# A change to a kernel

A Trainium2 kernel in raw Bass. Each change is traced through the code before it is run; then its result is given, and at the end why.

## The inputs

From the reference program:

~~~python
kernel_name = 'mk_perceiver_d1_seqx_r8_1e314c'
~~~

The reference program's inputs, by name, type and shape:

~~~text
x: float32 [1, 128, 512]
ctx_4096: float32 [1, 2048, 512]
L0_xattn_Wq: float32 [512, 512]
L0_xattn_Wk: float32 [512, 128]
L0_xattn_Wv: float32 [512, 128]
L0_xattn_Wo: float32 [512, 512]
L0_attn_in_proj_w: float32 [18560, 512]
L0_attn_conv_w: float32 [10240, 1, 4]
L0_attn_conv_b: float32 [10240]
L0_attn_dt_bias: float32 [128]
L0_attn_D: float32 [128]
L0_attn_norm_w: float32 [8192]
L0_attn_out_proj_w: float32 [512, 8192]
L0_ffn_W_gate: float32 [512, 8]
L0_ffn_b_gate: float32 [8]
L0_ffn_W_e: float32 [8, 512, 512]
L0_ffn_b_e: float32 [8, 512]
~~~

## The kernel

This version passes the check below. Parts that the changes do not touch are left out, as marked.

~~~python
from contextlib import ExitStack
import concourse.bass as bass
from concourse import mybir
F32 = mybir.dt.float32
BF16 = mybir.dt.bfloat16
ALU = mybir.AluOpType
ACT = mybir.ActivationFunctionType
AX = mybir.AxisListType
P = 128
DM = 512
KC = DM // P
SK = 2048
HD = 16
KVH = 8
REP = 4
NKB = SK // P
KCOLS, QCOLS = SK, REP * P
SLOTS = 3
# ... lines 19 to 22 left out
NG = 8
GH = 16
GB = 8
HB = GB // 2
TAPS = 4
PADW = P + TAPS - 1
# ... lines 29 to 37 stand in the diff
        def sb(name, shape, dt=F32):
            return ctx.enter_context(nc.sbuf_tensor(name, shape, dt))
        def sem(name):
            return ctx.enter_context(nc.semaphore(name))
        res = sb("res", [P, DM])
        xn = sb("xn", [P, DM])
        xT = sb("xT", [P, KC, P])
        cst = sb("cst", [P, C_END])
        identb = sb("identb", [P, P], BF16)
        par = sb("par", [P, NG + 2, GB * NPAR])
        cpar = sb("cpar", [P, GB, NPAR])
        wdt = sb("wdt", [P, KC, P])
        wgate = sb("wgate", [P, KC, NE])
        dtb = sb("dtb", [P, P])
# ... lines 52 to 57 stand in the diff
        wg = sb("wg", [P, GB, KC, P])
        wo = sb("wo", [P, GB * DM])
        wc_v = wo[:, :].rearrange("p (b k f) -> p b k f", b=GB, k=KC)
        wo_v = wo[:, :].rearrange("p (b n) -> p b n", b=GB)
# ... lines 62 to 68 stand in the diff
        stats = small[:, 0:6]
        mean = small[:, 6:7]
        mv2 = small[:, 6:8]
        vareps = small[:, 8:9]
        rstd = small[:, 9:10]
        neghalf = small[:, 10:11]
# ... lines 75 to 79 left out
        mparts = small[:, 28:32].bitcast(BF16).rearrange("p (r c) -> p r c", c=2)
        rden = small[:, 32:64]
        lg = small[:, 64:72]
# ... lines 83 to 89 stand in the diff
                out.append(arena[:, at:at + n])
                at += n
            assert at <= arena.shape[1], (at, arena.shape)
            return out
        ctx_s, woa_s, pvs_s, pb_s = carve(A, [4 * KC * 512, KC * DM, KVH * 512, 8 * 512])
        ctxT = ctx_s.rearrange("p (t k n) -> p t k n", t=4, k=KC)
        woa = woa_s.rearrange("p (k n) -> p k n", k=KC)
        pvs = pvs_s.rearrange("p (h n) -> p h n", h=KVH)
        pb = pb_s.rearrange("p (b n) -> p b n", b=8)
        resid = pb_s[:, 0:KCOLS + QCOLS]
# ... lines 100 to 108 stand in the diff
        parts = sp_s.bitcast(BF16).rearrange("p (c n) -> p c n", c=3)
# ... lines 110 to 119 stand in the diff
        em = em_s.rearrange("p (c h n) -> p c h n", c=4, h=4)
        sg = sg_s.rearrange("p (b n) -> p b n", b=GB)
# ... lines 122 to 132 stand in the diff
        cmp2 = yg_s[:, 64:128].rearrange("p (e j) -> p e j", e=NE)
        ld_x, ld_cst, ld_wq, ld_wk, ld_wv, ld_woa = map(sem, ["ld_x", "ld_cst", "ld_wq", "ld_wk", "ld_wv", "ld_woa"])
# ... lines 135 to 140 stand in the diff
        ln_step, rstd_ready, xt_psum, xt_copied = map(sem, ["ln_step", "rstd_ready", "xt_psum", "xt_copied"])
        qk_psum, part1, residual, part2, part3 = map(sem, ["qk_psum", "part1", "residual", "part2", "part3"])
        v_psum, v_copied, vslot_ready = map(sem, ["v_psum", "v_copied", "vslot_ready"])
        row_scores, row_maxed, m_step, m_rows, m_copied = map(
            sem, ["row_scores", "row_maxed", "m_step", "m_rows", "m_copied"])
        scores, probs, pv_groups, pv_saved = map(sem, ["scores", "probs", "pv_groups", "pv_saved"])
        combined, comb_copied_a, comb_copied_v, otr, onorm, attn_psum, attn_added = map(
            sem, ["combined", "comb_copied_a", "comb_copied_v", "otr", "onorm", "attn_psum", "attn_added"])
# ... lines 149 to 167 stand in the diff
            for t in range(1, 4):
                sp.dma_start(ctxT[:, t], d["ctx"][t]).then_inc(ld_ctx[t], 16)
            sp.dma_start(wv, d["wv"]).then_inc(ld_wv, 16)
            def stack_parts(i):
                s = i % SLOTS
                rows = slice(HD * i, HD * i + HD)
                for n, (kp, qp) in enumerate(PAIRS):
                    to = slice(HD * n, HD * n + HD)
                    sp.dma_start(kq[to, s, 0:KCOLS], parts[rows, kp, 0:KCOLS]).then_inc(ld_kq[s], 16)
                    sp.dma_start(kq[to, s, KCOLS:], parts[rows, qp, KCOLS:]).then_inc(ld_kq[s], 16)
            sp.wait_ge(part2, 5)
            sp.wait_ge(part3, 5)
            stack_parts(0)
            stack_parts(1)
            sp.dma_start(par[:], d["par"]).then_inc(ld_par, 16)
            sp.dma_start(dtb[:], d["dtb"].to_broadcast([P, P])).then_inc(ld_par, 16)
            sp.dma_start(bgate[:], d["bgate"].to_broadcast([P, NE])).then_inc(ld_par, 16)
            sp.dma_start(woa, d["woa"]).then_inc(ld_woa, 16)
# ... lines 186 to 191 stand in the diff
                stack_parts(i)
                if i == SLOTS:
                    sp.dma_start(wc_v, d["wbc"][1]).then_inc(ld_wo, 16)
                if i == SLOTS + 1:
                    sp.dma_start(wx[:], d["wx"][0]).then_inc(ld_wx, 16)
            sp.wait_ge(attn_psum, 1)
            sp.dma_start(be_s, d["be"].to_broadcast([P, NE * DM])).then_inc(ld_be, 16)
            sp.wait_ge(proj_psum, 2)
# ... lines 200 to 217 stand in the diff
            reload(0, first=True)
            with sp.Fori(1, NG - 1) as g:
                reload(g)
            reload(NG - 1, last=True)
            sp.wait_ge(e_added, NE)
            sp.dma_start(d["out"], res[:]).then_inc(stored, 16)
            sp.wait_ge(stored, 16)
        @block.gpsimd
# ... lines 226 to 240 stand in the diff
            pool.wait_ge(v_copied, 4)
            for i in range(SLOTS):
                v_slot(i, i)
            for i in range(SLOTS, KVH):
                pool.wait_ge(pv_groups, 4 * (i - SLOTS) + 4)
                v_slot(i, i % SLOTS)
            rstd_of(1)
            def conv_params(n):
                pool.tensor_copy(cpar[:], par[:, bass.ds(n, 1), :].rearrange("p o (b c) -> p (o b) c", c=NPAR)
                                 ).then_inc(cpar_set, 1)
            pool.wait_ge(ld_par, 48)
            conv_params(0)
# ... lines 253 to 265 stand in the diff
                    pool.wait_ge(sqs_ready, g)
# ... lines 267 to 294 stand in the diff
                group(g)
            group(NG - 1, last=True)
            norm_weight(NG - 1)
            group_rstd(NG - 1)
# ... lines 299 to 314 stand in the diff
            for t in range(4):
# ... lines 316 to 341 stand in the diff
            act.wait_ge(dt_step, 2)
            act.activation(ez, nz, ACT.Exp).then_inc(dt_act, 1)
            act.wait_ge(dt_step, 3)
            act.activation(lnz, ez1, ACT.Ln).then_inc(dt_act, 1)
            def evacuate(n, banks, first=False):
                for h in range(2):
# ... lines 348 to 350 left out
                    act.activation(pre[:, HB * h:HB * h + HB, TAPS - 1:],
                                   ps[:, banks + h, :].rearrange("p (b n) -> p b n", b=HB),
                                   ACT.Copy).then_inc(pre_ready, 1)
# ... lines 354 to 362 left out
            def square(g):
                act.wait_ge(yg_ready, g * 2 + 2)
                act.activation(xd, yg, ACT.Square).then_inc(sq_done, 1)
            def group(g, first=False):
                if not first:
# ... lines 368 to 379 stand in the diff
                    act.wait_ge(gate_psum, g * 2 + h + 1)
                    act.activation(sg[:, HB * h:HB * h + HB],
                                   ps[:, 2 + h, :].rearrange("p (b n) -> p b n", b=HB),
                                   ACT.Silu).then_inc(sg_done, 1)
# ... lines 384 to 387 left out
            def expert(e, s, first=False):
# ... lines 389 to 391 left out
                act.activation(re_[:, s], te[:, s], ACT.Relu,
                               scale=wsel[:, bass.ds(e, 1)]).then_inc(r_ready, 1)
# ... lines 394 to 400 left out
        def _(dve):
            def layer_norm(n):
                dve.bn_stats(stats, res[:]).then_inc(ln_step, 1)
                dve.wait_ge(ln_step, n * 4 + 1)
                dve.bn_aggr(mv2, stats).then_inc(ln_step, 1)
                dve.wait_ge(ln_step, n * 4 + 2)
                dve.tensor_scalar(vareps, small[:, 7:8], EPS, None, ALU.add).then_inc(ln_step, 1)
                dve.wait_ge(rstd_ready, n + 1)
                dve.tensor_scalar(xn[:], res[:], mean, rstd, ALU.subtract, ALU.mult).then_inc(ln_step, 1)
            def take_transposed(n, bank):
                dve.wait_ge(xt_psum, n + 1)
                dve.tensor_copy(xT[:], ps[:, bank, :].rearrange("p (k n) -> p k n", k=KC)).then_inc(xt_copied, 1)
            dve.wait_ge(ld_x, 16)
            layer_norm(0)
# ... lines 415 to 431 stand in the diff
            third_part(4)
            def maxima(i, first=False):
                for c in range(8):
# ... lines 435 to 445 left out
                dve.tensor_tensor(mparts[:, :, 1], nm, mparts[:, :, 0], ALU.subtract).then_inc(m_step, 1)
# ... lines 447 to 450 left out
            dve.tensor_copy(csb[:, 1], ps[:, 1, :]).then_inc(comb_copied_v, 1)
# ... lines 452 to 457 left out
            for f in range(2):
                dve.tensor_tensor(
# ... lines 460 to 462 left out
                    .to_broadcast([P, REP, 4, HD]), ALU.mult).then_inc(onorm, 1)
            take_transposed(1, 4)
            dve.wait_ge(attn_psum, 1)
            dve.tensor_tensor(res[:], ps[:, 5, :], res[:], ALU.add).then_inc(attn_added, 1)
# ... lines 467 to 470 left out
            def step(n):
                dve.wait_ge(dt_step, n)
            dve.wait_ge(dt_psum, 1)
            dve.wait_ge(ld_par, 48)
            dve.tensor_tensor(z, ps[:, 7, 0:P], dtb[:], ALU.add).then_inc(dt_step, 1)
            step(1)
            dve.scalar_tensor_tensor(nz, z, -1.0, z, ALU.mult, ALU.min).then_inc(dt_step, 1)
            dve.wait_ge(dt_act, 1)
            dve.tensor_scalar(ez1, ez, 1.0, None, ALU.add).then_inc(dt_step, 1)
            step(3)
            dve.tensor_scalar(dz, ez1, -1.0, 1e-30, ALU.add, ALU.max).then_inc(dt_step, 1)
            step(4)
            dve.reciprocal(rz, dz).then_inc(dt_step, 1)
            step(5)
            dve.tensor_tensor(rz, rz, ez, ALU.mult).then_inc(dt_step, 1)
            step(6)
            dve.wait_ge(dt_act, 2)
            dve.tensor_tensor(rz, rz, lnz, ALU.mult).then_inc(dt_step, 1)
            step(7)
            dve.scalar_tensor_tensor(dt[:], z, 0.0, rz, ALU.max, ALU.add).then_inc(dt_step, 1)
            step(8)
            dve.tensor_scalar(dt[:], dt[:], DT_MIN, DT_MAX, ALU.max, ALU.min).then_inc(dt_step, 1)
            step(9)
            dve.tensor_tensor(dA[:], dt[:], acoef, ALU.mult).then_inc(dt_step, 1)
            def conv(n, h):
                dve.wait_ge(pre_ready, n * 2 + h + 1)
                for k in reversed(range(TAPS)):
                    for b in range(HB * h, HB * h + HB):
                        done = n * 32 + 16 * h + HB * (TAPS - 1 - k) + b - HB * h
                        if k == TAPS - 1:
                            dve.tensor_scalar(xs[:, b], pre[:, b, k:k + P], cpar[:, b, k:k + 1],
                                              cpar[:, b, 4:5], ALU.mult, ALU.add).then_inc(conv_step, 1)
                        else:
# ... lines 504 to 511 stand in the diff
                    conv(n, h)
            def masked_cb():
                for h in range(2):
                    dve.wait_ge(cb_psum, h + 1)
                    dve.tensor_tensor(cbm[:, 4 * h:4 * h + 4],
                                      ps[:, 4 + h, :].rearrange("p (g n) -> p g n", g=4),
                                      tri.unsqueeze(1).to_broadcast([P, 4, P]), ALU.mult).then_inc(cb_ready, 1)
            def gated(g, first=False):
# ... lines 520 to 526 stand in the diff
                                      ps[:, 4 + h, :].rearrange("p (b n) -> p b n", b=HB),
                                      xd[:, HB * h:HB * h + HB], ALU.add).then_inc(u_done, 1)
                dve.wait_ge(sg_done, g * 2 + 2)
                for h in range(2):
                    dve.wait_ge(u_done, g * 2 + h + 1)
                    dve.tensor_tensor(yg[:, HB * h:HB * h + HB], yg[:, HB * h:HB * h + HB],
                                      sg[:, HB * h:HB * h + HB], ALU.mult).then_inc(yg_ready, 1)
# ... lines 534 to 538 left out
            def group_variance(g):
                dve.wait_ge(ss_psum, g + 1)
                dve.tensor_scalar(gvar, ps[:, 7, 0:1], 1.0 / GROUP, EPS, ALU.mult, ALU.add).then_inc(gvar_ready, 1)
            def add_group(g):
                dve.wait_ge(grstd_ready, g + 1)
                dve.wait_ge(o_psum, g + 1)
                dve.scalar_tensor_tensor(res[:], ps[:, 6, :], grstd, res[:], ALU.mult, ALU.add).then_inc(o_added, 1)
            def group(g, first=False, second=False):
# ... lines 547 to 557 left out
                if first:
                    masked_cb()
                    dve.wait_ge(cb_ready, 2)
# ... lines 561 to 593 left out
            dve.tensor_tensor(cmp2, cmp2, lower, ALU.mult).then_inc(gate_step, 1)
# ... lines 595 to 599 left out
            dve.tensor_scalar(wsel, rank, 1.5, 0.5, ALU.is_lt, ALU.mult).then_inc(gate_step, 1)
# ... lines 601 to 606 left out
            def add_expert(e, s, first=False):
# ... lines 608 to 610 left out
                dve.tensor_tensor(res[:], res[:], re_[:, s], ALU.add).then_inc(e_added, 1)
# ... lines 612 to 621 left out
        def _(pe):
            def transpose_xn(n, src, bank):
# ... lines 624 to 629 stand in the diff
            pe.wait_ge(xt_copied, 1)
            pe.wait_ge(ld_wq, 16)
            for r in range(REP):
                for k in range(KC):
# ... lines 634 to 654 stand in the diff
                r, half = c // 2, c % 2
                for j in range(2):
                    at = 1024 * half + 512 * j
# ... lines 658 to 664 stand in the diff
                                     start=True, stop=True, tile_position=(0, KROWS))
                last.then_inc(m_rows, 1)
            def columns(i, s, b, first=False):
                if b == 0:
                    pe.wait_ge(m_copied, i + 1)
                if not (first and b < 2):
# ... lines 671 to 718 stand in the diff
                for j in range(4):
                    last = pe.matmul(ps[32 * j:32 * j + 32, f, :], comb, pvs[:, 4 * f + j],
# ... lines 721 to 734 left out
            pe.wait_ge(ln_step, 8)
# ... lines 736 to 741 left out
            def project(w, banks, done):
                for b in range(GB):
                    for k in range(KC):
                        last = pe.matmul(ps[:, banks + b // HB, P * (b % HB):P * (b % HB) + P],
                                         w[:, b, k], xT[:, k], start=k == 0, stop=k == KC - 1)
                    if b % HB == HB - 1:
                        last.then_inc(done, 1)
            pe.wait_ge(ld_wg, 16)
# ... lines 750 to 765 stand in the diff
                    pe.wait_ge(pre_ready, 2)
                else:
# ... lines 768 to 773 stand in the diff
                                         start=True, stop=True)
                        if n % 4 == 3:
                            last.then_inc(cb_psum, 1)
                    pe.wait_ge(cb_ready, 2)
# ... lines 778 to 799 stand in the diff
                    for o in range(2):
                        h = 2 * b + o
                        last = pe.matmul(ps[64 * o:64 * o + 64, 4 + b // HB, P * (b % HB):P * (b % HB) + P],
                                         xdt[:, h], em[:, h // 4, h % 4], start=True, stop=True,
# ... lines 804 to 811 left out
            pe.wait_ge(ln_step, 12)
# ... lines 813 to 817 left out
            pe.wait_ge(ld_we, 16 * NE)
# ... lines 819 to 829 left out
                    expert(pair * 2 + u, u)
def kernel(x, ctx_4096, L0_xattn_Wq, L0_xattn_Wk, L0_xattn_Wv, L0_xattn_Wo, L0_attn_in_proj_w,
# ... lines 832 to 837 stand in the diff
    inter = NG * GROUP
    a = {}
    def by_partition(w):
        return w.reshape(KC, P, w.shape[-1]).transpose(1, 0, 2)
    i = np.arange(P)
# ... lines 843 to 854 stand in the diff
    a["wq"] = by_partition(wq)
    a["wk"] = by_partition(np.asarray(L0_xattn_Wk))
    a["wv"] = by_partition(np.asarray(L0_xattn_Wv))
    a["woa"] = by_partition(np.asarray(L0_xattn_Wo))
# ... lines 859 to 877 left out
    a["be"] = np.asarray(L0_ffn_b_e).reshape(1, NE * DM)
    nc = bacc.Bacc("TRN2", target_bir_lowering=False, num_devices=1)
    arrays, d = {}, {}
    for name, v in a.items():
# ... lines 882 to 887 stand in the diff
    return r.results[0]["out"]
~~~

## The check

Each version is built for the chip and then run in the instruction-level simulator with its race detector on. The run must end, and the outputs must be finite and agree with the reference within bounds. A version can fail by a data race, a semaphore race, a deadlock, NaN or inf, wrong values, a read of memory that it has not written, or a refusal by the build. The simulator fills memory that was never written with NaN and refuses most reads of bytes that still belong to an earlier tile.

## Change 1, to the kernel above

~~~diff
--- before.py
+++ after.py
@@ -29,9 +29,10 @@
 GROUP = GB * P
 NPAR = 8
 DT_MIN, DT_MAX = 0.001, 100.0
+CPARTS = 3
 NE = 8
 EPS = 1e-5
-C_ID, C_TRI, C_SEG, C_A, C_COMB, C_LT, C_END = 0, 128, 256, 384, 512, 544, 608
+C_ID, C_TRI, C_A, C_COMB, C_LT, C_END = 0, 128, 256, 384, 416, 480
 def build(nc, d):
     ctx = ExitStack()
     with ctx:
@@ -52,6 +53,8 @@
         bgate = sb("bgate", [P, NE])
         dt = sb("dt", [P, P])
         dA = sb("dA", [P, P])
+        csl = sb("csl", [P, P], BF16)
+        csr = sb("csr", [P, GH * P], BF16)
         sqs = sb("sqs", [P, P])
         small = sb("small", [P, 160])
         wx = sb("wx", [P, GB, KC, P])
@@ -62,7 +65,6 @@
         ps = ctx.enter_context(nc.psum_tensor("ps", [P, 8, 512], F32))
         ident = cst[:, C_ID:C_ID + P]
         tri = cst[:, C_TRI:C_TRI + P]
-        segm = cst[:, C_SEG:C_SEG + P]
         acoef = cst[:, C_A:C_A + P]
         comb = cst[:, C_COMB:C_COMB + 32]
         lower = cst[:, C_LT:C_LT + NE * NE].rearrange("p (e j) -> p e j", e=NE)
@@ -83,7 +85,7 @@
         rank = small[:, 72:80]
         wsel = small[:, 80:88]
         A = sb("arena_a", [P, 20480])
-        B = sb("arena_b", [P, 15360])
+        B = sb("arena_b", [P, 14336])
         def carve(arena, sizes):
             at, out = 0, []
             for n in sizes:
@@ -100,9 +102,9 @@
         we_s, be_s = carve(A, [NE * KC * DM, NE * DM])
         we = we_s.rearrange("p (e k n) -> p e k n", e=NE, k=KC)
         be = be_s.rearrange("p (e n) -> p e n", e=NE)
-        (wq_s, wk_s, wv_s, sp_s, kq_s, va_s, vw_s, cs_s) = carve(
+        (wq_s, wk_s, wv_s, sp_s, kq_s, va_s, vw_s) = carve(
             B, [KC * DM, KC * P, KC * P, 3 * (KCOLS + QCOLS) // 2, SLOTS * (KCOLS + QCOLS) // 2,
-                NKB * P, SLOTS * NKB * 32, 2 * 512])
+                NKB * P, SLOTS * NKB * 32])
         wq = wq_s.rearrange("p (k n) -> p k n", k=KC)
         wk = wk_s.rearrange("p (k n) -> p k n", k=KC)
         wv = wv_s.rearrange("p (k n) -> p k n", k=KC)
@@ -110,10 +112,10 @@
         kq = kq_s.bitcast(BF16).rearrange("p (s n) -> p s n", s=SLOTS)
         vall = va_s.rearrange("p (b h c) -> p b h c", b=NKB, h=KVH)
         vw = vw_s.rearrange("p (s b c) -> p s b c", s=SLOTS, b=NKB)
-        csb = cs_s.rearrange("p (f n) -> p f n", f=2)
-        otok = wq_s[:, 0:DM]
-        (pre_s, xs_s, xdt_s, em_s, sg_s, xd_s, yg_s, yw_s, sv_s, bt_s, ct_s, cb_s) = carve(
-            B, [GB * PADW, 1024, 1024, 2048, 1024, 1024, 1024, 1024, 1024, 1024, 1024, 1024])
+        csb = wq_s[:, 0:2 * 512].rearrange("p (f n) -> p f n", f=2)
+        otok = wq_s[:, 1024:1024 + DM]
+        (pre_s, xs_s, xdt_s, em_s, sg_s, xd_s, yg_s, yw_s, bt_s, ct_s, cb_s) = carve(
+            B, [GB * PADW, 1024, 1024, 2048, 1024, 1024, 1024, 1024, 1024, 1024, 1024])
         pre = pre_s.rearrange("p (b n) -> p b n", b=GB)
         xs = xs_s.rearrange("p (b n) -> p b n", b=GB)
         xdt = xdt_s.rearrange("p (h n) -> p h n", h=GH)
@@ -122,11 +124,12 @@
         xd = xd_s.rearrange("p (b n) -> p b n", b=GB)
         yg = yg_s.rearrange("p (b n) -> p b n", b=GB)
         yw = yw_s.rearrange("p (b n) -> p b n", b=GB)
-        sv = sv_s.rearrange("p (c h n) -> p c h n", c=2, h=4)
         bt = bt_s.rearrange("p (g n) -> p g n", g=NG)
         ct = ct_s.rearrange("p (g n) -> p g n", g=NG)
         cbm = cb_s.rearrange("p (g n) -> p g n", g=NG)
         z, nz, ez, ez1, lnz, dz, rz = (em_s[:, n * P:(n + 1) * P] for n in range(7))
+        csres = em_s[:, 7 * P:8 * P]
+        csparts = em_s[:, 8 * P:8 * P + CPARTS * P // 2].bitcast(BF16).rearrange("p (c n) -> p c n", c=CPARTS)
         te = xs_s.rearrange("p (b n) -> p b n", b=2)
         re_ = xdt_s.rearrange("p (b n) -> p b n", b=2)
         cmp1 = yg_s[:, 0:64].rearrange("p (e j) -> p e j", e=NE)
@@ -135,6 +138,7 @@
         ld_ctx = [sem(f"ld_ctx{t}") for t in range(4)]
         ld_par, ld_wdt, ld_wx, ld_wg, ld_wo, ld_we, ld_be = map(
             sem, ["ld_par", "ld_wdt", "ld_wx", "ld_wg", "ld_wo", "ld_we", "ld_be"])
+        cs_stored, ld_cs, ld_csconst = sem("cs_stored"), sem("ld_cs"), sem("ld_csconst")
         ld_kq = [sem(f"ld_kq{s}") for s in range(SLOTS)]
         stored = sem("stored")
         const_set, ident_set = sem("const_set"), sem("ident_set")
@@ -149,19 +153,19 @@
         dt_psum, dt_step, dt_act = map(sem, ["dt_psum", "dt_step", "dt_act"])
         proj_psum, pre_ready, conv_step, silu_done, cpar_set = map(
             sem, ["proj_psum", "pre_ready", "conv_step", "silu_done", "cpar_set"])
-        cb_psum, cb_ready, sv_ready, seg_psum, decay_done, em_ready = map(
-            sem, ["cb_psum", "cb_ready", "sv_ready", "seg_psum", "decay_done", "em_ready"])
+        cb_psum, cb_ready, cs_psum, cs_step, seg_psum, clamped, decay_done, em_ready = map(
+            sem, ["cb_psum", "cb_ready", "cs_psum", "cs_step", "seg_psum", "clamped", "decay_done", "em_ready"])
         xtok_psum, xdt_ready, xd_ready, gate_psum, sg_done, y_psum, u_done, yg_ready = map(
             sem, ["xtok_psum", "xdt_ready", "xd_ready", "gate_psum", "sg_done", "y_psum", "u_done", "yg_ready"])
         sq_done, sqs_ready, ss_psum, gvar_ready, grstd_ready, yw_ready, o_psum, o_added = map(
             sem, ["sq_done", "sqs_ready", "ss_psum", "gvar_ready", "grstd_ready", "yw_ready", "o_psum", "o_added"])
         lg_psum, gate_step, e_psum, t_ready, r_ready, e_added = map(
             sem, ["lg_psum", "gate_step", "e_psum", "t_ready", "r_ready", "e_added"])
+        chunks = [(slice(0, 512), 0), (slice(KCOLS, KCOLS + QCOLS), 7)]
+        chunks += [(slice(512 * n, 512 * n + 512), n) for n in range(1, 4)]
         block = ctx.enter_context(nc.Block())
         @block.sync
         def _(sp):
-            sp.dma_start(res[:], d["x"]).then_inc(ld_x, 16)
-            sp.dma_start(cst[:], d["cst"]).then_inc(ld_cst, 16)
             sp.dma_start(wk, d["wk"]).then_inc(ld_wk, 16)
             sp.dma_start(ctxT[:, 0], d["ctx"][0]).then_inc(ld_ctx[0], 16)
             sp.dma_start(wq, d["wq"]).then_inc(ld_wq, 16)
@@ -186,6 +190,8 @@
             stack_parts(2)
             sp.dma_start(wdt[:], d["wdt"]).then_inc(ld_wdt, 16)
             sp.dma_start(wgate[:], d["wgate"]).then_inc(ld_wdt, 16)
+            sp.dma_start(csl[:], d["csl"]).then_inc(ld_csconst, 16)
+            sp.dma_start(csr[:], d["csr"]).then_inc(ld_csconst, 16)
             sp.dma_start(wg[:], d["wbc"][0]).then_inc(ld_wg, 16)
             for i in range(SLOTS, KVH):
                 sp.wait_ge(scores, NKB * (i - 2))
@@ -200,18 +206,32 @@
             sp.dma_start(wg[:], d["wg"][0]).then_inc(ld_wg, 16)
             sp.wait_ge(proj_psum, 4)
             sp.dma_start(wo_v, d["wout"][0]).then_inc(ld_wo, 16)
+            def stack_cs(g):
+                sp.dma_start(csl[CPARTS:CPARTS + GH * CPARTS, :],
+                             d["cs"][bass.ds(g * GH, GH)].rearrange("h c n -> (h c) n")).then_inc(ld_cs, 16)
+                sp.dma_start(csr[0:CPARTS, :].rearrange("c (h n) -> c h n", h=GH),
+                             d["cs"][bass.ds(g * GH, GH)].rearrange("h c n -> c h n")).then_inc(ld_cs, 16)
+            sp.wait_ge(cs_step, 4)
+            sp.dma_start(d["cs"], csparts).then_inc(cs_stored, 16)
+            sp.wait_ge(cs_stored, 16)
+            sp.wait_ge(ld_csconst, 32)
+            stack_cs(0)
+            def load_expert(e):
+                sp.dma_start(we[:, bass.ds(e, 1)].rearrange("p o k n -> p (o k) n"),
+                             d["we"][bass.ds(e, 1)].rearrange("o p k n -> (o p) k n")).then_inc(ld_we, 16)
             def reload(g, first=False, last=False):
                 if not last:
                     sp.wait_ge(proj_psum, g * 2 + 6)
                     sp.dma_start(wx[:], d["wx"][bass.ds(g + 1, 1)].rearrange("o p b k f -> (o p) b k f")
                                  ).then_inc(ld_wx, 16)
-                sp.dma_start(we[:, bass.ds(g, 1)].rearrange("p o k n -> p (o k) n"),
-                             d["we"][bass.ds(g, 1)].rearrange("o p k n -> (o p) k n")).then_inc(ld_we, 16)
+                load_expert(g)
                 if not first:
                     sp.wait_ge(o_psum, g)
                     sp.dma_start(wo_v, d["wout"][bass.ds(g, 1)].rearrange("o p b n -> (o p) b n")
                                  ).then_inc(ld_wo, 16)
                 if not last:
+                    sp.wait_ge(seg_psum, g * 4 + 4)
+                    stack_cs(g + 1)
                     sp.wait_ge(gate_psum, g * 2 + 2)
                     sp.dma_start(wg[:], d["wg"][bass.ds(g + 1, 1)].rearrange("o p b k f -> (o p) b k f")
                                  ).then_inc(ld_wg, 16)
@@ -226,15 +246,15 @@
         def _(pool):
             fills = [(neghalf, -0.5), (ones1, 1.0), (vw[:, :, :, HD:32], 1.0)]
             fills += [(kq[KROWS:KROWS + MROWS, s, 0:KCOLS], 1.0) for s in range(SLOTS)]
+            def rstd_of(n):
+                pool.wait_ge(ln_step, n * 4 + 3)
+                pool.tensor_tensor(rstd, vareps, neghalf, ALU.pow).then_inc(rstd_ready, 1)
             for n, (what, value) in enumerate(fills):
                 if n:
                     pool.wait_ge(const_set, n)
+                if n == 1:
+                    rstd_of(0)
                 pool.memset(what, value).then_inc(const_set, 1)
-            def rstd_of(n):
-                pool.wait_ge(ln_step, n * 4 + 3)
-                pool.tensor_tensor(rstd, vareps, neghalf, ALU.pow).then_inc(rstd_ready, 1)
-            pool.wait_ge(const_set, 6)
-            rstd_of(0)
             def v_slot(i, s):
                 pool.tensor_copy(vw[:, s, :, 0:HD],
 vall[:, :, i, :]).then_inc(vslot_ready, 1)
@@ -253,13 +273,6 @@
             for n in (1, 2):
                 pool.wait_ge(conv_step, n * 32)
                 conv_params(n)
-            def masked_dA(g, c, wait):
-                if wait:
-                    pool.wait_ge(seg_psum, g * 4 + c - 1)
-                pool.tensor_tensor(
-                    sv[:, c % 2], tri.unsqueeze(1).to_broadcast([P, 4, P]),
-                    dA[:, bass.ds(g * GH + c * 4, 4)].unsqueeze(2).to_broadcast([P, 4, P]),
-                    ALU.mult).then_inc(sv_ready, 1)
             def skip_term(g, first=False):
                 pool.wait_ge(silu_done, g * 2 + 6)
                 if not first:
@@ -267,28 +280,27 @@
                 dcol = par[:, bass.ds(g + 2, 1), :].rearrange("p o (b c) -> p (o b) c", c=NPAR)[:, :, 5:6]
                 pool.tensor_tensor(xd, xs, dcol.to_broadcast([P, GB, P]), ALU.mult).then_inc(xd_ready, 1)
             def norm_weight(g, first=False):
-                pool.wait_ge(yg_ready, g * 2 + 2)
                 if not first:
                     pool.wait_ge(o_psum, g)
-                wcol = par[:, bass.ds(g + 2, 1), :].rearrange("p o (b c) -> p (o b) c", c=NPAR)[:, :, 6:7]
-                pool.tensor_tensor(yw, yg, wcol.to_broadcast([P, GB, P]), ALU.mult).then_inc(yw_ready, 1)
+                for h in range(2):
+                    pool.wait_ge(yg_ready, g * 2 + h + 1)
+                    wcol = par[:, bass.ds(g + 2, 1), HB * NPAR * h:HB * NPAR * (h + 1)].rearrange(
+                        "p o (b c) -> p (o b) c", c=NPAR)[:, :, 6:7]
+                    at = slice(HB * h, HB * h + HB)
+                    pool.tensor_tensor(yw[:, at], yg[:, at], wcol.to_broadcast([P, HB, P]),
+                                       ALU.mult).then_inc(yw_ready, 1)
             def group_rstd(g):
                 pool.wait_ge(gvar_ready, g + 1)
                 pool.tensor_tensor(grstd, gvar, neghalf, ALU.pow).then_inc(grstd_ready, 1)
             def group(g, first=False, last=False):
                 if not first:
                     norm_weight(g - 1, first=isinstance(g, int) and g == 1)
-                for c in (0, 1):
-                    masked_dA(g, c, wait=not first)
                 if not first:
                     group_rstd(g - 1)
-                for c in (2, 3):
-                    masked_dA(g, c, wait=True)
                 skip_term(g, first)
                 if not last:
                     pool.wait_ge(conv_step, g * 32 + 96)
                     conv_params(g + 3)
-            pool.wait_ge(dt_step, 10)
             group(0, first=True)
             group(1)
             with pool.Fori(2, NG - 1) as g:
@@ -299,16 +311,14 @@
             rstd_of(2)
         @block.scalar
         def _(act):
-            def chunk(n):
-                return slice(KCOLS, KCOLS + QCOLS) if n == 0 else slice(512 * (n - 1), n * 512)
-            def bank(n):
-                return 7 if n == 0 else n - 1
+            act.dma_start(res[:], d["x"]).then_inc(ld_x, 16)
+            act.dma_start(cst[:], d["cst"]).then_inc(ld_cst, 16)
             def second_part(n):
                 act.wait_ge(residual, n + 1)
-                act.activation(parts[:, 1, chunk(n)], resid[:, chunk(n)], ACT.Copy).then_inc(part2, 1)
+                act.activation(parts[:, 1, chunks[n][0]], resid[:, chunks[n][0]], ACT.Copy).then_inc(part2, 1)
             for n in range(5):
                 act.wait_ge(qk_psum, n + 1)
-                act.activation(parts[:, 0, chunk(n)], ps[:, bank(n), :], ACT.Copy).then_inc(part1, 1)
+                act.activation(parts[:, 0, chunks[n][0]], ps[:, chunks[n][1], :], ACT.Copy).then_inc(part1, 1)
                 if n:
                     second_part(n - 1)
             second_part(4)
@@ -316,26 +326,30 @@
                 act.wait_ge(v_psum, t + 1)
                 act.activation(vall[:, t * 4:t * 4 + 4], ps[:, 4 + t % 2, :].rearrange(
                     "p (b h c) -> p b h c", b=4, h=KVH), ACT.Copy).then_inc(v_copied, 1)
-            def attend(i, s, first=False):
+            def take_maxima(i, s):
                 act.wait_ge(m_rows, i + 1)
                 act.activation(kq[KROWS:KROWS + MROWS, s, KCOLS:], ps[KROWS:KROWS + MROWS, 7, :],
                                ACT.Copy).then_inc(m_copied, 1)
+            def save_pv(i):
+                act.wait_ge(pv_groups, i * 4 + 4)
+                act.activation(pvs[:, bass.ds(i, 1)].rearrange("p o n -> p (o n)"), ps[:, 6, :],
+                               ACT.Copy).then_inc(pv_saved, 1)
+            def attend(i, s, first=False, last=False):
                 for b in range(NKB):
-                    if b == 4 and not first:
+                    if b == 2 and not first:
                         save_pv(i - 1)
+                    if b == NKB - 1 and not last:
+                        take_maxima(i + 1, (s + 1) % SLOTS)
                     act.wait_ge(scores, i * NKB + b + 1)
                     if not first or b >= 8:
                         act.wait_ge(pv_groups, i * 4 + b // 4 - 1)
                     act.activation(pb[:, b % 8], ps[:, 4 + b % 2, :], ACT.Exp, scale=SCALE).then_inc(probs, 1)
-            def save_pv(i):
-                act.wait_ge(pv_groups, i * 4 + 4)
-                act.activation(pvs[:, bass.ds(i, 1)].rearrange("p o n -> p (o n)"), ps[:, 6, :],
-                               ACT.Copy).then_inc(pv_saved, 1)
+            take_maxima(0, 0)
             attend(0, 0, first=True)
             with act.Fori(0, 2) as t:
                 for u in range(3):
                     attend(t * 3 + (1 + u), (1 + u) % SLOTS)
-            attend(KVH - 1, (KVH - 1) % 3)
+            attend(KVH - 1, (KVH - 1) % SLOTS, last=True)
             save_pv(KVH - 1)
             act.wait_ge(combined, 1)
             act.activation(csb[:, 0], ps[:, 0, :], ACT.Copy).then_inc(comb_copied_a, 1)
@@ -368,12 +382,17 @@
                     square(g - 1)
                 evacuate(g + 2, 0)
                 silu(g + 2, xs)
-                if not first:
+                if first:
+                    act.wait_ge(cs_stored, 16)
+                else:
                     act.wait_ge(y_psum, g * 2)
                 for c in range(4):
                     act.wait_ge(seg_psum, g * 4 + c + 1)
                     act.activation(em[:, c], ps[:, 4 + c % 2, :].rearrange("p (h n) -> p h n", h=4),
-                                   ACT.Exp).then_inc(decay_done, 1)
+                                   ACT.Relu, scale=-1.0).then_inc(clamped, 1)
+                for c in range(4):
+                    act.wait_ge(clamped, g * 4 + c + 1)
+                    act.activation(em[:, c], em[:, c], ACT.Exp, scale=-1.0).then_inc(decay_done, 1)
                 if not first:
                     act.wait_ge(yg_ready, g * 2)
                 for h in range(2):
@@ -415,17 +434,13 @@
             dve.wait_ge(ld_cst, 16)
             dve.tensor_copy(identb[:], ident).then_inc(ident_set, 1)
             take_transposed(0, 6)
-            def chunk(n):
-                return slice(KCOLS, KCOLS + QCOLS) if n == 0 else slice(512 * (n - 1), n * 512)
-            def bank(n):
-                return 7 if n == 0 else n - 1
             def third_part(n):
                 dve.wait_ge(part2, n + 1)
-                dve.tensor_tensor(parts[:, 2, chunk(n)], resid[:, chunk(n)], parts[:, 1, chunk(n)],
+                dve.tensor_tensor(parts[:, 2, chunks[n][0]], resid[:, chunks[n][0]], parts[:, 1, chunks[n][0]],
                                   ALU.subtract).then_inc(part3, 1)
             for n in range(5):
                 dve.wait_ge(part1, n + 1)
-                dve.tensor_tensor(resid[:, chunk(n)], ps[:, bank(n), :], parts[:, 0, chunk(n)],
+                dve.tensor_tensor(resid[:, chunks[n][0]], ps[:, chunks[n][1], :], parts[:, 0, chunks[n][0]],
                                   ALU.subtract).then_inc(residual, 1)
                 if n:
                     third_part(n - 1)
@@ -504,8 +519,19 @@
                             dve.wait_ge(conv_step, done - HB + 1)
                             dve.scalar_tensor_tensor(xs[:, b], pre[:, b, k:k + P], cpar[:, b, k:k + 1],
                                                      xs[:, b], ALU.mult, ALU.add).then_inc(conv_step, 1)
+            def cs_parts():
+                dve.wait_ge(cs_psum, 1)
+                dve.tensor_copy(csparts[:, 0], ps[:, 7, P:2 * P]).then_inc(cs_step, 1)
+                dve.wait_ge(cs_step, 1)
+                dve.tensor_tensor(csres, ps[:, 7, P:2 * P], csparts[:, 0], ALU.subtract).then_inc(cs_step, 1)
+                dve.wait_ge(cs_step, 2)
+                dve.tensor_copy(csparts[:, 1], csres).then_inc(cs_step, 1)
+                dve.wait_ge(cs_step, 3)
+                dve.tensor_tensor(csparts[:, 2], csres, csparts[:, 1], ALU.subtract).then_inc(cs_step, 1)
             for n in (0, 1):
                 dve.wait_ge(cpar_set, n + 1)
+                if n:
+                    cs_parts()
                 if n:
                     dve.wait_ge(silu_done, 2)
                 for h in range(2):
@@ -520,7 +546,7 @@
                 dve.wait_ge(xd_ready, g + 1)
                 if not first:
                     dve.wait_ge(sq_done, g)
-                    dve.wait_ge(yw_ready, g)
+                    dve.wait_ge(yw_ready, g * 2)
                 for h in range(2):
                     dve.wait_ge(y_psum, g * 2 + h + 1)
                     dve.tensor_tensor(yg[:, HB * h:HB * h + HB],
@@ -624,6 +650,13 @@
                 for k in range(KC):
                     last = pe.transpose(ps[:, bank, P * k:P * k + P], src[:, P * k:P * k + P], ident)
                 last.then_inc(xt_psum, 1)
+            def project_k(t):
+                pe.wait_ge(ld_ctx[t], 16)
+                for k in range(KC):
+                    last = pe.matmul(ps[:, t, :], wk[:, k], ctxT[:, t, k], start=k == 0, stop=k == KC - 1)
+                last.then_inc(qk_psum, 1)
+            pe.wait_ge(ld_wk, 16)
+            project_k(0)
             pe.wait_ge(ld_cst, 16)
             pe.wait_ge(ln_step, 4)
             transpose_xn(0, xn, 6)
@@ -634,21 +667,19 @@
                     last = pe.matmul(ps[:, 7, P * r:P * r + P], wq[:, k, P * r:P * r + P], xT[:, k],
                                      start=k == 0, stop=k == KC - 1)
             last.then_inc(qk_psum, 1)
-            pe.wait_ge(ld_wk, 16)
-            for t in range(4):
-                pe.wait_ge(ld_ctx[t], 16)
+            for t in range(1, 4):
+                project_k(t)
+            pe.wait_ge(ld_wv, 16)
+            def project_v(t, b):
+                if b == 0 and t >= 2:
+                    pe.wait_ge(v_copied, t - 1)
                 for k in range(KC):
-                    last = pe.matmul(ps[:, t, :], wk[:, k], ctxT[:, t, k], start=k == 0, stop=k == KC - 1)
-                last.then_inc(qk_psum, 1)
-            pe.wait_ge(ld_wv, 16)
-            for t in range(4):
-                if t >= 2:
-                    pe.wait_ge(v_copied, t - 1)
-                for b in range(4):
-                    for k in range(KC):
-                        last = pe.matmul(ps[:, 4 + t % 2, P * b:P * b + P], ctxT[:, t, k, P * b:P * b + P],
-                                         wv[:, k], start=k == 0, stop=k == KC - 1)
-                last.then_inc(v_psum, 1)
+                    last = pe.matmul(ps[:, 4 + t % 2, P * b:P * b + P], ctxT[:, t, k, P * b:P * b + P],
+                                     wv[:, k], start=k == 0, stop=k == KC - 1)
+                if b == 3:
+                    last.then_inc(v_psum, 1)
+            for n in range(8):
+                project_v(n // 4, n % 4)
             def rows(i, s, c, first=False):
                 if not first:
                     pe.wait_ge(row_maxed, i * 8 + c - 1)
@@ -658,7 +689,7 @@
                     last = pe.matmul(ps[:, 2 * (c % 2) + j, :], kq[0:KROWS, s, KCOLS + P * r:KCOLS + P * r + P],
                                      kq[0:KROWS, s, at:at + 512], start=True, stop=True)
                 last.then_inc(row_scores, 1)
-            def maxima_to_rows(i, s):
+            def maxima_to_rows(i):
                 pe.wait_ge(m_step, i * 3 + 3)
                 for r in range(REP):
                     last = pe.matmul(ps[KROWS:KROWS + MROWS, 7, P * r:P * r + P], mparts[:, r], identb[:],
@@ -671,48 +702,57 @@
                     pe.wait_ge(probs, i * NKB + b - 1)
                 pe.matmul(ps[:, 4 + b % 2, :], kq[0:KROWS + MROWS, s, P * b:P * b + P],
                           kq[0:KROWS + MROWS, s, KCOLS:], start=True, stop=True).then_inc(scores, 1)
-            def product(i, s, grp, first=False):
+            def product(i, s, grp):
                 pe.wait_ge(probs, i * NKB + 4 * grp + 4)
                 if grp == 0:
                     pe.wait_ge(vslot_ready, i + 1)
-                    if not first:
-                        pe.wait_ge(pv_saved, i)
                 for j in range(4):
                     last = pe.matmul(ps[32 * j:32 * j + 32, 6, :], vw[:, s, 4 * grp + j], pb[:, (4 * grp + j) % 8],
                                      start=grp == 0, stop=grp == 3, tile_position=(0, 32 * j))
                 last.then_inc(pv_groups, 1)
+            def quarter(i, s, grp, turns=None, ahead=True, maxima=True):
+                n, c = (i + 1, 2 * grp + 2) if grp < 3 else (i + 2, 0)
+                slot = (s + (1 if grp < 3 else 2)) % SLOTS
+                first = isinstance(i, int) and i == 0
+                columns(i, s, 4 * grp, first)
+                columns(i, s, 4 * grp + 1, first)
+                if grp:
+                    product(i, s, grp - 1)
+                elif not first:
+                    product(i - 1, (s + 2) % SLOTS, 3)
+                columns(i, s, 4 * grp + 2, first)
+                columns(i, s, 4 * grp + 3, first)
+                if ahead:
+                    if grp == 3:
+                        pe.wait_ge(ld_kq[slot], turns)
+                    rows(n, slot, c)
+                if grp == 3 and maxima:
+                    maxima_to_rows(i + 1)
+                if ahead:
+                    rows(n, slot, c + 1)
             pe.wait_ge(const_set, 6)
             pe.wait_ge(part3, 5)
             pe.wait_ge(ld_kq[0], 192)
             for c in range(8):
                 rows(0, 0, c, first=c < 2)
+                project_v(2 + c // 4, c % 4)
+            pe.wait_ge(ld_kq[1], 192)
+            rows(1, 1, 0)
+            rows(1, 1, 1)
             pe.wait_ge(ident_set, 1)
+            maxima_to_rows(0)
             pe.wait_ge(v_copied, 4)
-            def stage(i, s, t=None, u=None, **kw):
-                n = (s + 1) % SLOTS
-                turns = (u + 2) // SLOTS + 1 if t is not None else (i + 1) // SLOTS + 1
-                def ahead(c):
-                    if kw.get("last"):
-                        return
-                    if c == 0:
-                        pe.wait_ge(ld_kq[n], 192 * turns if t is None else t * 192 + 192 * turns)
-                    rows(i + 1, n, c)
-                first = kw.get("first", False)
-                ahead(0)
-                if not first:
-                    product(i - 1, (s + 2) % SLOTS, 3, first=False)
-                maxima_to_rows(i, s)
-                for b in range(NKB):
-                    columns(i, s, b, first)
-                    if b % 2 == 1 and (b + 1) // 2 <= 7:
-                        ahead((b + 1) // 2)
-                    if b in (5, 9, 13):
-                        product(i, s, (b - 5) // 4, first)
-            stage(0, 0, first=True)
+            quarter(0, 0, 0)
             with pe.Fori(0, 2) as t:
                 for u in range(3):
-                    stage(t * 3 + (1 + u), (1 + u) % SLOTS, t=t, u=u)
-            stage(KVH - 1, (KVH - 1) % SLOTS, last=True)
+                    turns = t * 192 + 192 * ((u + 2) // SLOTS + 1)
+                    for grp in range(1, 4):
+                        quarter(t * 3 + u, u, grp, turns)
+                    quarter(t * 3 + (u + 1), (u + 1) % SLOTS, 0)
+            for grp in range(1, 4):
+                quarter(KVH - 2, (KVH - 2) % SLOTS, grp, ahead=grp < 3)
+            for grp in range(4):
+                quarter(KVH - 1, (KVH - 1) % SLOTS, grp, ahead=False, maxima=False)
             product(KVH - 1, (KVH - 1) % SLOTS, 3)
             pe.wait_ge(pv_saved, KVH)
             for f in range(2):
@@ -750,16 +790,32 @@
             project(wg, 0, proj_psum)
             pe.wait_ge(ld_wo, 16)
             project(wc_v, 2, proj_psum)
+            pe.wait_ge(dt_step, 10)
+            pe.matmul(ps[:, 7, P:2 * P], dA[:], tri, start=True, stop=True).then_inc(cs_psum, 1)
             def out_proj(g, first=False):
                 pe.wait_ge(sqs_ready, g + 1)
                 pe.matmul(ps[:, 7, 0:1], sqs[:], ones1, start=True, stop=True).then_inc(ss_psum, 1)
                 pe.wait_ge(ld_wo, g * 16 + 32)
-                pe.wait_ge(yw_ready, g + 1)
                 if not first:
                     pe.wait_ge(o_added, g)
                 for b in range(GB):
+                    if b % HB == 0:
+                        pe.wait_ge(yw_ready, g * 2 + b // HB + 1)
                     last = pe.matmul(ps[:, 6, :], yw[:, b], wo_v[:, b], start=b == 0, stop=b == GB - 1)
                 last.then_inc(o_psum, 1)
+            def segments(g, cs):
+                for c in cs:
+                    if c >= 2:
+                        pe.wait_ge(clamped, g * 4 + c - 1)
+                    pe.matmul(ps[:, 4 + c % 2, :], csl[:], csr[:, 512 * c:512 * c + 512],
+                              start=True, stop=True).then_inc(seg_psum, 1)
+            def gates(g, first=False):
+                pe.wait_ge(ld_wg, g * 16 + 32)
+                if first:
+                    pe.wait_ge(pre_ready, 4)
+                else:
+                    pe.wait_ge(sg_done, g * 2)
+                project(wg, 2, gate_psum)
             def group(g, first=False, second=False):
                 pe.wait_ge(ld_wx, g * 16 + 16)
                 if first:
@@ -768,6 +824,7 @@
                     pe.wait_ge(xdt_ready, g * 2)
                 project(wx, 0, proj_psum)
                 if first:
+                    gates(g, first=True)
                     pe.wait_ge(silu_done, 4)
                     for n in range(NG):
                         last = pe.matmul(ps[:, 4 + n // 4, P * (n % 4):P * (n % 4) + P], bt[:, n], ct[:, n],
@@ -778,22 +835,16 @@
                 else:
                     out_proj(g - 1, first=second)
                     pe.wait_ge(u_done, g * 2)
-                for c in range(4):
-                    pe.wait_ge(sv_ready, g * 4 + c + 1)
-                    if c >= 2:
-                        pe.wait_ge(decay_done, g * 4 + c - 1)
-                    pe.matmul(ps[:, 4 + c % 2, :], segm, sv[:, c % 2], start=True, stop=True).then_inc(seg_psum, 1)
+                pe.wait_ge(ld_cs, g * 32 + 32)
+                segments(g, (0, 1))
                 for h in range(2):
                     pe.wait_ge(silu_done, g * 2 + h + 5)
                     for b in range(HB):
                         last = pe.transpose(ps[:, h, P * b:P * b + P], xs[:, HB * h + b], ident)
                     last.then_inc(xtok_psum, 1)
-                pe.wait_ge(ld_wg, g * 16 + 32)
-                if first:
-                    pe.wait_ge(pre_ready, 4)
-                else:
-                    pe.wait_ge(sg_done, g * 2)
-                project(wg, 2, gate_psum)
+                segments(g, (2, 3))
+                if not first:
+                    gates(g)
                 pe.wait_ge(em_ready, g * 4 + 4)
                 pe.wait_ge(xdt_ready, g * 2 + 2)
                 for b in range(GB):
@@ -832,6 +883,7 @@
            L0_attn_conv_w, L0_attn_conv_b, L0_attn_dt_bias, L0_attn_D, L0_attn_norm_w,
            L0_attn_out_proj_w, L0_ffn_W_gate, L0_ffn_b_gate, L0_ffn_W_e, L0_ffn_b_e):
     import numpy as np
+    from ml_dtypes import bfloat16 as bf16
     import concourse.bacc as bacc
     from concourse.bass_utils import run_bass_kernel_spmd
     f = np.float32
@@ -843,12 +895,17 @@
     cst = np.zeros((P, C_END), f)
     cst[:, C_ID:C_ID + P] = np.eye(P)
     cst[:, C_TRI:C_TRI + P] = i[:, None] <= i[None, :]
-    cst[:, C_SEG:C_SEG + P] = i[:, None] > i[None, :]
     cst[:, C_A:C_A + P] = -(i[None, :] + 1.0)
     cst[:, C_COMB:C_COMB + HD] = (i % 32)[:, None] == np.arange(HD)[None, :]
     cst[:, C_COMB + HD:C_COMB + 32] = ((i % 32) == HD)[:, None]
     cst[:, C_LT:C_END] = np.tril(np.ones((NE, NE)), -1).ravel()[None, :]
     a["cst"] = cst
+    csl = np.zeros((P, P), bf16)
+    csl[:CPARTS] = 1
+    csr = np.zeros((P, GH, P), bf16)
+    for h in range(GH):
+        csr[CPARTS * (h + 1):CPARTS * (h + 2), h] = -1
+    a["csl"], a["csr"] = csl, csr.reshape(P, GH * P)
     a["x"] = np.asarray(x).reshape(P, DM)
     a["ctx"] = np.asarray(ctx_4096).reshape(4, 512, KC, P).transpose(0, 3, 2, 1)
     wq = np.asarray(L0_xattn_Wq).reshape(DM, KVH, REP, HD).transpose(0, 2, 1, 3).reshape(DM, DM)
@@ -882,6 +939,7 @@
         v = np.ascontiguousarray(v)
         arrays[f"in_{name}"] = v
         d[name] = nc.dram_tensor(f"in_{name}", v.shape, mybir.dt.from_np(v.dtype), kind="ExternalInput").ap()
+    d["cs"] = nc.dram_tensor("cs_parts", (P, CPARTS, P), BF16).ap()
     d["out"] = nc.dram_tensor("out", (1, P, DM), F32, kind="ExternalOutput").ap().rearrange("a b c -> (a b) c")
     build(nc, d)
     r = run_bass_kernel_spmd(nc, [arrays], core_ids=[0])
~~~

### Trace

1. The diff, hunk by hunk.
- Constants: `CPARTS = 3`; `C_SEG` goes, so `C_END` is 480.
- Buffers: bf16 `csl` [P,128] and `csr` [P,2048] are added; arena B shrinks to 14336; `cs_s` and `sv` go; `csb` moves into `wq_s` and `otok` shifts within it; `csres` and `csparts` sit in `em_s`.
- Semaphores: `cs_stored`, `ld_cs`, `ld_csconst`, `cs_psum`, `cs_step`, `clamped` come; `sv_ready` goes.
- `chunks`: order K0, Q, K1, K2, K3.
- SP: `x` and `cst` move to ACT's queue; `csl`/`csr` loads, the `d["cs"]` store and `stack_cs` are added.
- Pool: `rstd_of(0)` moves into the fill loop; `masked_dA` goes; `norm_weight` runs in halves.
- ACT: `take_maxima` and `save_pv` are placed inside `attend`; Relu then Exp on `em`.
- DVE: `cs_parts`; the `yw_ready` wait is doubled.
- PE: `project_k(0)` first, `project_v` interleaved, `quarter` replaces `stage`, the `pv_saved` wait in `product` goes, `segments` and `gates` are added.
- Host: `csl`, `csr` and the DRAM tensor `cs_parts`.

2. Sizes. First carve of B: 2048+512+512+3840+3840+2048+1536 = 14336, exactly the arena. Second: 1048+1024+1024+2048+7·1024 = 12312. Per partition, B loses 4096 bytes and `cst` 512, while `csl`+`csr` add 256+4096, so the net is −256 bytes. `cst` offsets: comb 384..416, lt 416..480. All fit.

3. `csb` at `wq_s` 0..1024 and `otok` 1024..1536. Is `wq` dead? Q projection is far earlier on PE than `combined`, on which ACT waits. Later `pre` (0..1048) and `xs` (1048..2072) cover them. ACT reaches `evacuate` after `dt_step` 2, and DVE reaches the dt steps after `attn_psum`, which follows PE's use of `otok`. Both close.

4. Projection order. PE increments `qk_psum` for K0 (bank 0), Q (bank 7), K1..K3, matching `chunks`. Its first wait, `ld_wk`, and `ld_ctx[0]` head SP's queue without waits. The transpose waits on `ld_cst` and `ln_step` 4; `rstd_of(0)` runs after `const_set` 1, so `neghalf` is written. The remaining fills reach 6 before PE's `const_set` 6. No cycle.

5. Interleaved `project_v`. Tiles 0 and 1 use banks 4 and 5 before the row loop; tile 2 waits `v_copied` 1, tile 3 waits 2. Rows use banks 0..3, already drained by `part3` 5. `columns` on bank 4 starts after `v_copied` 4. `ctxT` shares no bytes with `pb`, `pvs` or `woa`. Closed.

6. Row lookahead. `rows(1,1,0)` waits `row_maxed` 7, `rows(1,1,1)` waits 8; both come from head 0, which needs nothing later from PE. `quarter(0,0,0)` issues chunks 2,3 of head 1, grp 1 chunks 4,5, grp 2 chunks 6,7, and grp 3 chunk 0 of head 2, then `maxima_to_rows(1)`, then chunk 1. The load count for head i+2 is t+(u+2)//3+1 turns: t=0,u=0 slot 2 gives 192; u=1 slot 0 gives 384; t=1,u=2 is head 7, slot 1, 192+384 = 576, its third load. SP's `stack_parts(i+2)` waits scores 16·i, long met. Tail: head 6 grp 0 in the loop, grps 1,2 finish head 7's chunks, grp 3 makes `maxima_to_rows(7)`, head 7 looks no further. Every chunk appears once.

7. Does `take_maxima(i+1)` at b==15 lock ACT and PE? It waits `m_rows` i+2. PE must first pass `columns(i,15)`, which waits probs 16i+14, given by b=0..13. `product(i,2)` needs 16i+12. ACT has issued b=14 by then. DVE's maxima of head i+1 have all eight chunks. `columns(i+1,0)` waits `m_copied` i+2 and probs 16i+15, both supplied. Lines inside `maxima` are left out, but all chunks and the preceding `m_rows` are available. The rows `KROWS:KROWS + MROWS` of the slot written were last read by head i−2, finished on PE. Bank 7 is rewritten only after `columns(i,0)` waited for the earlier `m_copied`.

8. The removed wait: what stops `product(i,s,0)` overwriting bank 6 before `save_pv(i-1)` has read it? It waits probs 16i+4, the activation for b=3. `save_pv(i-1)` is issued ahead of b=2 on ACT, whose queue the Trainium skill describes as strict FIFO. That wording alone concerns the queue; it does not spell out that completion of a later ACTIVATE proves an earlier read has completed. Two ACTIVATEs (b=2, b=3) lie between, each fed through the same pipeline one element per cycle, and the one counted semaphore `probs` already relies on ACT finishing in order. The order is thus likely but rests on the engine order. For deadlock: `save_pv` waits `pv_groups` 4i, from `product(i-1,3)` after `columns(i,1)`, needing probs 16i only. `pb` reuse: b=8 waits group 4i+1, supplied in grp 1. Fine.

9. Cumulative sums. `pe.matmul(ps[:, 7, P:2 * P], dA[:], tri, ...)` gives, for head h, the sum of dA over t≤n. It follows `dt_step` 10, whose chain comes after `z` was read from bank 7. `cs_parts` splits fp32 into three bf16 parts, each step waiting on the last. `csparts` has 384 bf16 = 192 words, at 1024..1216 of `em_s`, past `csres` at 896..1024.

10. DRAM round trip. SP waits `cs_step` 4, stores, waits `cs_stored` 16 and `ld_csconst` 32, then loads. `csl` rows 3..50 receive (h c); `csr` rows 0..2 receive cs by (h n). The host fills `csl` rows 0..2 with 1 and `csr` rows 3(h+1)..3(h+1)+2, block h, with −1; the rest are zeros. Product: cs[n]−cs[s], equal to the old sum over s<t≤n. No unwritten byte is read. ACT's first write to `em` waits `cs_stored` 16, behind DVE's last use of `csres`.

11. Values for n<s: the difference is positive, so Relu with scale −1 gives 0 and Exp gives 1; `cbm` is zero there through `tri`. No overflow. Three parts keep about 24 bits; with sums of order 10⁴ the absolute error is about 10⁻³ in an exponent, acceptable for terms that decay quickly.

12. Reload per group. PE waits `ld_cs` 32g+32; SP reloads only after `seg_psum` 4g+4, so no wait mixes two loads. Segments 2 and 3 wait `clamped` 4g+1 and 4g+2, the drains of banks 4 and 5. Banks 4,5 before: `cb_ready` 2 or `u_done` 2g. ACT's Relu on `em` waits `y_psum` 2g; Exp waits its own `clamped`. SP's order (o_psum, seg_psum, gate_psum) matches PE's order in groups 1..6; for group 0 gates come earlier, and the gate wait is already met.

13. `gates(0)` early: needs `ld_wg` 32, loaded after `proj_psum` 2, and `pre_ready` 4, which ACT reaches after DVE's `conv(0)`. DVE's `cs_parts` follows `conv(0)` and needs `cs_psum`, which PE issued before group 0. No cycle.

14. `yw_ready` now counts two per group: DVE waits 2g, PE waits 2g+1 then 2g+2. Pool half 0 reads `yg` after `yg_ready` 2g+1; `yw` reuse waits `o_psum` g. The removed `dt_step` wait on Pool served only `masked_dA`.

15. Weighing. No certain fault remains. The riskiest access is bank 6 at `product(i,s,0)`, closed by `pe.wait_ge(probs, i * NKB + 4 * grp + 4)` with `save_pv` placed two activations earlier in ACT's order; a race there is the main residual risk, numerical error the next. The forecast is a pass.

Verdict before the run: it passes the check (chance of passing: 84 in 100).

### Result

The version passed the check.

## Why change 1 passed

A near version read memory that it had not written, or went out of bounds:

~~~text
RuntimeError: Attempt to read data for psum tensor ps (id: 1) accessed memory that's uninitialized
~~~

From that version to this one (the hunks that bear on the fault; one other is left out):

~~~diff
--- before.py
+++ after.py
@@ -162,4 +162,6 @@
         lg_psum, gate_step, e_psum, t_ready, r_ready, e_added = map(
             sem, ["lg_psum", "gate_step", "e_psum", "t_ready", "r_ready", "e_added"])
+        chunks = [(slice(0, 512), 0), (slice(KCOLS, KCOLS + QCOLS), 7)]
+        chunks += [(slice(512 * n, 512 * n + 512), n) for n in range(1, 4)]
         block = ctx.enter_context(nc.Block())
         @block.sync
@@ -312,14 +314,10 @@
             act.dma_start(res[:], d["x"]).then_inc(ld_x, 16)
             act.dma_start(cst[:], d["cst"]).then_inc(ld_cst, 16)
-            def chunk(n):
-                return slice(KCOLS, KCOLS + QCOLS) if n == 0 else slice(512 * (n - 1), n * 512)
-            def bank(n):
-                return 7 if n == 0 else n - 1
             def second_part(n):
                 act.wait_ge(residual, n + 1)
-                act.activation(parts[:, 1, chunk(n)], resid[:, chunk(n)], ACT.Copy).then_inc(part2, 1)
+                act.activation(parts[:, 1, chunks[n][0]], resid[:, chunks[n][0]], ACT.Copy).then_inc(part2, 1)
             for n in range(5):
                 act.wait_ge(qk_psum, n + 1)
-                act.activation(parts[:, 0, chunk(n)], ps[:, bank(n), :], ACT.Copy).then_inc(part1, 1)
+                act.activation(parts[:, 0, chunks[n][0]], ps[:, chunks[n][1], :], ACT.Copy).then_inc(part1, 1)
                 if n:
                     second_part(n - 1)
@@ -437,15 +435,11 @@
             dve.tensor_copy(identb[:], ident).then_inc(ident_set, 1)
             take_transposed(0, 6)
-            def chunk(n):
-                return slice(KCOLS, KCOLS + QCOLS) if n == 0 else slice(512 * (n - 1), n * 512)
-            def bank(n):
-                return 7 if n == 0 else n - 1
             def third_part(n):
                 dve.wait_ge(part2, n + 1)
-                dve.tensor_tensor(parts[:, 2, chunk(n)], resid[:, chunk(n)], parts[:, 1, chunk(n)],
+                dve.tensor_tensor(parts[:, 2, chunks[n][0]], resid[:, chunks[n][0]], parts[:, 1, chunks[n][0]],
                                   ALU.subtract).then_inc(part3, 1)
             for n in range(5):
                 dve.wait_ge(part1, n + 1)
-                dve.tensor_tensor(resid[:, chunk(n)], ps[:, bank(n), :], parts[:, 0, chunk(n)],
+                dve.tensor_tensor(resid[:, chunks[n][0]], ps[:, chunks[n][1], :], parts[:, 0, chunks[n][0]],
                                   ALU.subtract).then_inc(residual, 1)
                 if n:
~~~

The easiest place to break is the pairing of `qk_psum` counts with PSUM banks. PE now starts with `project_k(0)`, which fills bank 0 and gives count 1. The query projection into bank 7 gives count 2, and `project_k(1)` to `project_k(3)` give 3 to 5. ACT waits `act.wait_ge(qk_psum, n + 1)`, so entry n must name what PE finished n-th. `chunks = [(slice(0, 512), 0), (slice(KCOLS, KCOLS + QCOLS), 7)]`, continued with 1 to 3, does that for ACT, and DVE uses the same list.

The near version kept `return 7 if n == 0 else n - 1`. With PE's new order, count 1 released a copy from bank 7 while only bank 0 had been written; the query matmuls come later, after `transpose_xn(0, xn, 6)`. The message names `ps` and uninitialized data, not the instruction; ACT's first `part1` copy is the likely reader. In the passing kernel before the change the same helper was right, because PE produced the query chunk first.

The rule comes from the code: a count does not prove what the producing engine issues after the increment that reaches it. That the run fails on unwritten memory comes from the check. What such a read would return on a chip was not run.

The trace in hindsight. The forecast was right. Step 4 decided it: "PE increments `qk_psum` for K0 (bank 0), Q (bank 7), K1..K3, matching `chunks`" is exactly what the near version lacked, though step 15 ranked bank 6 as the riskiest. 

The pass settles, for the simulator and its race detector, step 8's open ordering of `save_pv` before `product(i,s,0)`, and the cycle questions in steps 6, 7 and 13. It settles nothing about the chip. Step 11's "sums of order 10⁴" is a guess about inputs; the pass shows the error is within bounds for the tested ones. Step 13 on `pre_ready` 4 and step 6 on `maxima` lean on left-out lines.

To carry over. When a change reorders the producers that share one counted semaphore, list which bank each count now stands for and check every consumer's index-to-bank map, on each engine, against that list.
